# A change to a kernel

A Trainium2 kernel in raw Bass. Each change is traced through the code before it is run; then its result is given, and at the end why.

## The inputs

From the reference program:

~~~python
kernel_name = 'mk_vit_tower_postln_d2_tok_img1024_r4_90ddb8'
~~~

The reference program's inputs, by name, type and shape:

~~~text
x: float32 [64, 3, 128, 128]
L0_tok_Wp: float32 [256, 768]
L0_tok_b: float32 [256]
L0_attn_wq: float32 [256, 256]
L0_attn_wk: float32 [256, 256]
L0_attn_wv: float32 [256, 256]
L0_attn_wo: float32 [256, 256]
L0_ffn_w1: float32 [1024, 256]
L0_ffn_b1: float32 [1024]
L0_ffn_w2: float32 [256, 1024]
L0_ffn_b2: float32 [256]
L1_attn_Wq: float32 [16, 256, 64]
L1_attn_Wk: float32 [16, 256, 64]
L1_attn_Wv: float32 [16, 256, 64]
L1_attn_proj_w: float32 [256, 1024]
L1_attn_proj_b: float32 [256]
L1_ffn_Wg: float32 [8, 256]
L1_ffn_W1: float32 [8, 1024, 256]
L1_ffn_b1: float32 [8, 1024]
L1_ffn_Wo: float32 [256, 512]
L1_ffn_bo: float32 [256]
~~~

## The kernel

This version passes the check below. Parts that the changes do not touch are left out, as marked.

~~~python
from contextlib import ExitStack
import numpy as np
import concourse.bass as bass
from concourse import mybir
F32 = mybir.dt.float32
BF16 = mybir.dt.bfloat16
U32 = mybir.dt.uint32
ALU = mybir.AluOpType
ACT = mybir.ActivationFunctionType
AX = mybir.AxisListType
P = 128
IMAGES, TOK, DIM = 64, 64, 256
# ... lines 13 to 16 left out
DC = DIM // P
# ... lines 18 to 20 left out
VW = DK0 + 1
HID = 1024
HC = HID // P
HEADS1, DK1 = 16, 64
EXPERTS, FF = 8, 512
ROUND = 12582912.0
# ... lines 27 to 29 left out
def on(t, n):
    return not isinstance(t, int) or 0 <= t < n
def wait(eng, sem, value):
    if not isinstance(value, int) or value > 0:
        eng.wait_ge(sem, value)
def wait_apart(eng, sem, value):
    wait(eng, sem, value)
    eng.nop(nofuse=True)
def in_pairs(eng, step, n, apart=4):
    for t in range(apart):
        step(t, t % 2, t // 2)
    with eng.Fori(apart // 2, n // 2 - 1) as pair:
        step(2 * pair, 0, pair)
        step(2 * pair + 1, 1, pair)
    for t in (n - 2, n - 1):
        step(t, t % 2, n // 2 - 1)
# ... lines 46 to 51 left out
        ins = nc.tensor.matmul(out, sl, mh, start=False, stop=last and k == n - 1)
    return ins
def build(nc, A, out, upto=9):
    ctx = ExitStack()
    with ctx:
        def sb(name, shape, dt=F32, c=None):
            return (c or ctx).enter_context(nc.sbuf_tensor(name, shape, dt))
# ... lines 59 to 69 left out
        S = dict(sb=sb, ps=ps, sem=sem, h=h, ident=ident, ident_bf=ident_bf,
                 bn=bn, mv=mv, rstd=rstd, neg_half=neg_half)
        with ExitStack() as mlp:
            S.update(w1q=sb("w1q", [P, DC, HID], BF16, mlp), w2q=sb("w2q", [P, HC, DIM], BF16, mlp),
                     b1=sb("b1", [P, HC], F32, mlp), b2=sb("b2", [P, DIM], F32, mlp),
# ... lines 75 to 86 left out
def store_h(nc, S, out):
    stored = S["sem"]("stored")
    with nc.Block() as block:
        @block.sync
        def _(sp):
            sp.dma_start(out.rearrange("(t p) d -> p t d", p=P), S["h"][:, :, :]).then_inc(stored, 16)
            sp.wait_ge(stored, 16)
def embed_and_rotary_attention(nc, A, S):
# ... lines 95 to 97 left out
    N = TILES
    PT = N // 4
    with ExitStack() as c:
        def sb(name, shape, dt=F32):
            return S["sb"](name, shape, dt, c)
# ... lines 103 to 107 left out
        for name, n in (("wp", PC * DIM), ("wqkv", DC * 3 * DIM), ("wo", DC * DIM)):
            whole[name] = sb(name, [P, n])
            parts[name] = (sb(name + "_hi", [P, n], BF16), sb(name + "_lo", [P, n], BF16))
        w1f = sb("w1f", [P, DC * HID])
        w2f = sb("w2f", [P, HC * DIM])
# ... lines 113 to 124 left out
        hT_hi = sb("hT_hi", [P, DC * P], BF16)
        hT_lo = sb("hT_lo", [P, DC * P], BF16)
# ... lines 127 to 137 left out
        aT_hi = sb("aT_hi", [P, DC * P], BF16)
        aT_lo = sb("aT_lo", [P, DC * P], BF16)
# ... lines 140 to 168 left out
        def chunks(pair, n, k0=0):
# ... lines 170 to 178 left out
        with nc.Block() as block:
            @block.sync
            def _(sp):
# ... lines 182 to 185 left out
                for part in range(4):
# ... lines 187 to 193 left out
                    if part == 0:
                        for dst, name in ((w1f, "w1"), (w2f, "w2"), (S["b1"], "b1"), (S["b2"], "b2")):
                            sp.dma_start(dst[:, :], A[name]).then_inc(mlp_in, 16)
            @block.scalar
            def _(act):
# ... lines 199 to 207 left out
                def body(t, par, _):
# ... lines 209 to 241 left out
                in_pairs(act, body, N)
# ... lines 243 to 245 left out
            def _(pool):
# ... lines 247 to 253 left out
                for tile in range(2):
                    for b in range(2):
                        for half in range(2):
                            col = half * VW + DK0
                            nc.gpsimd.memset(vpair[tile][b][64 * half:64 * half + 64, :, col:col + 1],
# ... lines 259 to 261 left out
                def split(t, part):
                    src = patches[:, t - (part - part % 2) * PT, :]
                    wait(pool, emb_done, t)
                    nc.gpsimd.tensor_copy(x_hi[:, :], src).then_inc(x_split, 1)
                    wait_apart(pool, x_split, 2 * t + 1)
                    nc.gpsimd.tensor_tensor(x_lo[:, :], src, x_hi[:, :],
                                            ALU.subtract).then_inc(x_split, 1)
# ... lines 269 to 271 left out
                def norm(t):
                    wait(pool, var_ready, 2 * t + 2)
                    wait_apart(pool, ln_ready, t)
                    nc.gpsimd.tensor_scalar(rstd[:, :], mv[:, 1:2], EPS, None, ALU.add).then_inc(rstd_ready, 1)
# ... lines 276 to 281 left out
                for part in range(4):
                    pool.wait_ge(patches_in[part], 16)
                    if part == 0:
                        for t in (1, 2, 3):
                            split(t, 0)
                            save(t)
                            if t == 3:
                                pool.wait_ge(wmax_ready, 2)
                                nc.gpsimd.partition_all_reduce(wall[:, :], wmax[:, :], P,
                                                               bass.bass_isa.ReduceOp.max
                                                               ).then_inc(wall_ready, 1)
                                norm(0)
                    with pool.Fori(max(4, part * PT), (part + 1) * PT) as t:
# ... lines 295 to 300 left out
            def _(dve):
                dve.wait_ge(weights_in, 48)
                for n, name in enumerate(("wp", "wqkv", "wo")):
                    dve.wait_ge(w_hi, n + 1)
                    nc.vector.tensor_tensor(parts[name][1][:, :], whole[name][:, :], parts[name][0][:, :],
                                            ALU.subtract).then_inc(w_lo, 1)
                dve.wait_ge(consts_in, 16 * CONSTANTS)
                nc.vector.tensor_tensor(posb[:, :], posb[:, :], tokb[:, :], ALU.add).then_inc(setup_dve, 1)
                def largest(n):
                    nc.vector.tensor_reduce(wmax[:, n:n + 1], (w1f, w2f)[n][:, :], AX.X, ALU.max,
                                            apply_absolute_value=True).then_inc(wmax_ready, 1)
                def scales():
                    dve.wait_ge(wall_ready, 1)
                    nc.vector.tensor_scalar(S["wscale"][:, :], wall[:, :], 1e-6, 1.0 / 127.0,
                                            ALU.max, ALU.mult).then_inc(setup_dve, 1)
# ... lines 316 to 318 left out
                def quantise(n):
                    w, q = ((w1f, S["w1q"]), (w2f, S["w2q"]))[n]
                    nc.vector.tensor_scalar(w[:, :], w[:, :], winv[:, n:n + 1], ROUND,
                                            ALU.mult, ALU.add).then_inc(wq_round, 1)
                    dve.wait_ge(wq_round, n + 1)
                    nc.vector.tensor_scalar(q[:, :, :].rearrange("p a b -> p (a b)"), w[:, :], ROUND, None,
                                            ALU.subtract).then_inc(setup_dve, 1)
                def embedded(t):
# ... lines 327 to 329 left out
                    nc.vector.tensor_tensor(fresh[:, :], emb, posb[:, :], ALU.add).then_inc(h0_ready, 1)
                def normalise(t):
                    wait(dve, rstd_ready, 2 * t + 2)
                    nc.vector.tensor_scalar(h[:, t, :], h[:, t, :], mv[:, 0:1], rstd[:, 0:1],
                                            ALU.subtract, ALU.mult).then_inc(ln_ready, 1)
                    wait(dve, ln_ready, t + 1)
                    nc.vector.tensor_reduce(amax[:, bass.ds(t, 1)] if not isinstance(t, int) else amax[:, t:t + 1],
                                            h[:, t, :], AX.X, ALU.max,
                                            apply_absolute_value=True)
                def body(t, par, _):
                    if on(t - 2, N):
                        wait(dve, aT_hi_ready, t - 1)
                        wait(dve, wo_done, t - 2)
                        nc.vector.tensor_tensor(aT_lo[:, :], ps_t[:, 0:DIM], aT_hi[:, :],
                                                ALU.subtract).then_inc(aT_lo_ready, 1)
                    if on(t, N):
                        wait(dve, hT_hi_ready, t + 1)
                        wait(dve, v_done, t)
                        nc.vector.tensor_tensor(hT_lo[:, :], tr[:, :], hT_hi[:, :],
                                                ALU.subtract).then_inc(hT_lo_ready, 1)
                    if on(t - 1, N):
# ... lines 351 to 356 left out
                        nc.vector.tensor_tensor(shifted[:, :].rearrange("p (j a b) -> p j a b", j=4, b=TOK), s4,
                                                t3.unsqueeze(3).to_broadcast([P, 4, 4, TOK]),
                                                ALU.subtract).then_inc(shift_ready, 1)
                    if on(t - 2, N):
                        wait(dve, wo_done, t - 1)
                        wait(dve, h0_saved, t - 1)
                        nc.vector.tensor_tensor(h[:, t - 2, :], out0, h[:, t - 2, :],
                                                ALU.add).then_inc(res_ready, 1)
                    if on(t, N):
                        wait(dve, qk_done, t + 1)
                        nc.vector.tensor_tensor(rot_a[:, :].rearrange("p (s n) -> p s n", s=2), ps_qk,
                                                rope_c[:, :].rearrange("p (s n) -> p s n", s=2), ALU.mult)
# ... lines 369 to 371 left out
                        nc.vector.tensor_tensor(dst[:, :, :, 0], pair[:, :, :, 1], sgn[:, :, :, 0], ALU.mult)
                        nc.vector.tensor_tensor(dst[:, :, :, 1], pair[:, :, :, 0], sgn[:, :, :, 1],
                                                ALU.mult).then_inc(rot_parts, 1)
# ... lines 375 to 377 left out
                        nc.vector.tensor_tensor(s[:, :, 0:DK0], rot_a[:, :].rearrange("p (n d) -> p n d", d=DK0),
                                                rot_b[:, :].rearrange("p (n d) -> p n d", d=DK0),
                                                ALU.add).then_inc(rotated, 1)
# ... lines 381 to 387 left out
                    if on(t - 1, N):
# ... lines 389 to 397 left out
                        nc.vector.tensor_tensor(att[:, :].rearrange("p (a j d) -> p j a d", j=4, d=DK0),
# ... lines 399 to 401 left out
                                                ALU.mult).then_inc(att_ready, 1)
                    if on(t - 2, N):
                        normalise(t - 2)
                    if isinstance(t, int) and t in (0, 1, 2):
                        if t == 0:
                            dve.wait_ge(mlp_in, 64)
                        if t < 2:
                            largest(t)
                        else:
                            scales()
                            quantise(0)
                    elif isinstance(t, int) and t == 3:
                        quantise(1)
# ... lines 415 to 417 left out
                in_pairs(dve, body, N)
# ... lines 419 to 421 left out
            def _(pe):
# ... lines 423 to 426 left out
                def transposes(dst, src, n):
                    for k in range(n):
                        ins = nc.tensor.transpose(dst[:, k * P:(k + 1) * P], src[:, k * P:(k + 1) * P], ident[:, :])
                    return ins
# ... lines 431 to 444 left out
                def body(t, par, _):
# ... lines 446 to 449 left out
                    if on(t - 2, N):
                        wait(pe, att_ready, t - 1)
                        transposes(ps_t, att, DC).then_inc(aT_done, 1)
                    if on(t, N):
                        wait(pe, h0_ready, t + 1)
                        transposes(tr, fresh, DC).then_inc(hT_done, 1)
# ... lines 456 to 471 left out
                    if on(t, N):
                        for b in range(2):
                            for half in range(2):
                                col = 2 * DIM + half * P
                                ins = split_matmul(nc, ps_v[64 * half:64 * half + 64, b, :],
                                                   both(hT_hi, hT_lo, P, 64 * b, 64 * b + 64),
                                                   wqkv(col, col + P))
# ... lines 479 to 487 left out
                    if on(t - 1, N):
                        wait(pe, pT_a_ready, t)
                        wait(pe, pT_b_ready, t)
                        wait(pe, v_ready, t)
                        wait(pe, att_ready, t - 1)
                        for b in range(2):
                            tk = slice(64 * b, 64 * b + 64)
                            for pr in range(PAIRS):
                                ins = nc.tensor.matmul(ps_o[tk, pr * 2 * VW:(pr + 1) * 2 * VW], probsT[:, pr, tk],
                                                       vpair[1 - par][b][:, pr, :], start=True, stop=True)
                        ins.then_inc(pv_done, 1)
                pe.wait_ge(consts_in, 16 * CONSTANTS)
                pe.wait_ge(w_hi, 4)
                pe.wait_ge(w_lo, 3)
                pe.wait_ge(setup_pool, 9)
                embed(0)
                in_pairs(pe, body, N)
                body(N, 0, 0)
                body(N + 1, 1, 0)
def quantised_mlp(nc, A, S):
    h, w1q, w2q, b1, b2 = S["h"], S["w1q"], S["w2q"], S["b1"], S["b2"]
    bn, mv, rstd, neg_half, amax, wscale = (S["bn"], S["mv"], S["rstd"], S["neg_half"], S["amax"], S["wscale"])
    N = TILES
    CH = 4
    CHUNKS = N // CH
    W = CH * P
    with ExitStack() as c:
        def sb(name, shape, dt=F32):
            return S["sb"](name, shape, dt, c)
        def ps(name, shape, dt=F32):
            return S["ps"](name, shape, dt, c)
# ... lines 519 to 528 stand in the diff
        ps_f = ps("ps_f", [P, 4, 512])
# ... lines 530 to 537 stand in the diff
                for col, (ready, done) in ((scale_x, ("x_max", "x_all")), (scale_h, ("h_max", "h_all"))):
# ... lines 539 to 544 stand in the diff
                    nc.gpsimd.tensor_scalar(rstd[:, :], mv[:, 1:2], EPS, None, ALU.add).then_inc(s["mlp_rstd"], 1)
# ... lines 546 to 554 stand in the diff
                    nc.vector.tensor_reduce(col[:, 0:1], data, AX.X, ALU.max).then_inc(s[mx], 1)
                    dve.wait_ge(s[all_], 1)
                    nc.vector.tensor_scalar(col[:, 2:3], col[:, 1:2], 1e-6, 1.0 / 127.0,
                                            ALU.max, ALU.mult).then_inc(s[done], 1)
                    dve.wait_ge(s[done], 1)
                    nc.vector.reciprocal(col[:, 3:4], col[:, 2:3]).then_inc(s[done], 1)
                    nc.vector.tensor_tensor(col[:, 4:5], col[:, 2:3], wscale[:, w:w + 1],
                                            ALU.mult).then_inc(s[done], 1)
                    dve.wait_ge(s[done], 3)
# ... lines 564 to 606 stand in the diff
                    nc.vector.bn_aggr(mv[:, :], bn[:, :]).then_inc(s["mlp_var"], 1)
                def normalise(t):
                    wait(dve, s["mlp_rstd"], 2 * t + 2)
                    nc.vector.tensor_scalar(h[:, t, :], h[:, t, :], mv[:, 0:1], rstd[:, 0:1],
# ... lines 611 to 633 stand in the diff
                    nc.scalar.activation(hq[u][:, :, :], hidden[:, :, bass.ts(t, P)], ACT.Copy,
                                         bias=-ROUND).then_inc(s["hq_ready"], 1)
                lower(0, 0)
                lower(1, 1)
                with act.Fori(1, N // 2) as pair:
                    lower(2 * pair, 0)
# ... lines 640 to 646 stand in the diff
                        for k in range(DC):
                            ins = nc.tensor.transpose(ps_x[:, k, j * P:(j + 1) * P],
# ... lines 649 to 671 stand in the diff
                    down(2 * pair, 0)
                    down(2 * pair + 1, 1)
def cross_head_attention(nc, A, S):
    h, ident, ident_bf = S["h"], S["ident"], S["ident_bf"]
    bn, mv, rstd, neg_half = S["bn"], S["mv"], S["rstd"], S["neg_half"]
    MACRO = 2 * P
    M = TOKENS // MACRO
    GROUPS = MACRO // 4
    UNITS = M * 4
    UG = 16
    R = 3 * HEADS1 * DK1 // MACRO
    QKV = 3 * HEADS1 * DK1
    OC = HEADS1 * DK1 // P
    with ExitStack() as c:
        def sb(name, shape, dt=F32):
            return S["sb"](name, shape, dt, c)
        def ps(name, shape, dt=F32):
            return S["ps"](name, shape, dt, c)
        qkv = [sb(f"qkv{par}", [P, 3, GROUPS, HEADS1, 4]) for par in range(2)]
        w_hi, w_lo = sb("wqkv1_hi", [P, DC * QKV], BF16), sb("wqkv1_lo", [P, DC * QKV], BF16)
        wp_hi, wp_lo = sb("wp1_hi", [P, OC * DIM], BF16), sb("wp1_lo", [P, OC * DIM], BF16)
        stage = qkv[1][:, :, :, :, :].rearrange("p x g i t -> p (x g i t)")
        stage_w = stage[:, 0:DC * QKV].rearrange("p (kk n) -> p kk n", kk=DC)
        stage_p = stage[:, DC * QKV:DC * QKV + OC * DIM]
        def weights(n, w, p):
            if n == 3:
                return p
            w = w.rearrange("p (kk n) -> p kk n", kk=DC) if len(w.shape) == 2 else w
            return w[:, :, n * QKV // 3:(n + 1) * QKV // 3]
        mask = sb("mask1", [P, 512], BF16)
        mask_f = sb("mask1_f", [P, 512])
        bp = sb("bp", [P, DIM])
        hs = sb("hs", [P, 2, DIM])
        hT_hi = [sb(f"h1T_hi{u}", [P, DC, MACRO], BF16) for u in range(2)]
        hT_lo = [sb(f"h1T_lo{u}", [P, DC, MACRO], BF16) for u in range(2)]
# ... lines 707 to 715 left out
        ps_tr = ps("ps_tr1", [P, DC, MACRO])
# ... lines 717 to 721 left out
        ps_y = ps("ps_y1", [P, 512])
# ... lines 723 to 729 left out
        def rows(m):
            return h[:, 2 * m:2 * m + 2, :] if isinstance(m, int) else h[:, bass.ts(m, 2), :]
        def sequence(eng, body):
            body(0, 0)
            body(1, 1)
            with eng.Fori(1, M // 2 - 1) as pair:
# ... lines 736 to 739 left out
        with nc.Block() as block:
            @block.sync
            def _(sp):
# ... lines 743 to 748 left out
                with sp.Fori(0, TILES) as j:
                    sp.wait_ge(s["a1_norm"], j + 1)
                    sp.dma_start(S["h_rows"][bass.ts(j, P), :], h[:, j, :]).then_inc(s["h_out"], 16)
# ... lines 752 to 757 left out
            def _(act):
# ... lines 759 to 776 left out
                def body(m, par):
                    for u in range(4):
# ... lines 779 to 794 left out
                        if on(k - 1, UNITS):
# ... lines 796 to 798 left out
                            src = ps_o[:, :].rearrange("p (ca m two t) -> p two m ca t", ca=8, two=2, t=4)
                            half = slice(64 * ((u - 1) % 2), 64 * ((u - 1) % 2) + 64)
                            dst = oT_hi[:, :, half].rearrange("p m (ca pp t) -> p pp m ca t", pp=2, t=4)
                            for pp in range(2):
                                for ip in range(2):
                                    ins = nc.scalar.copy(dst[64 * ip:64 * ip + 64, pp], src[64 * pp:64 * pp + 64, ip])
# ... lines 805 to 821 left out
            def _(pool):
                def fetch(m):
# ... lines 824 to 827 left out
                    nc.gpsimd.tensor_tensor(rows(m), rows(m), bp[:, :].unsqueeze(1).to_broadcast([P, 2, DIM]),
                                            ALU.add).then_inc(s["hb_ready"], 1)
                def body(m, par):
                    for u in range(4):
# ... lines 832 to 834 left out
                        if on(k, UNITS):
                            wait(pool, s["a1_inv"], k + 1)
                            wait(pool, s["a1_pT_done"], k)
                            nc.gpsimd.tensor_tensor(normed[:, :].rearrange("p (a b) -> p a b", b=64),
                                                    probs[:, :].rearrange("p (a b) -> p a b", b=64),
                                                    inv[:, :].unsqueeze(2).to_broadcast([P, 8, 64]),
                                                    ALU.mult).then_inc(s["a1_normed"], 1)
                        if u % 2 and on(tile_index(m, u), TILES):
# ... lines 843 to 845 left out
                            nc.gpsimd.tensor_scalar(rstd[:, :], mv[:, 1:2], EPS, None,
                                                    ALU.add).then_inc(s["a1_rstd"], 1)
# ... lines 848 to 854 left out
            def _(dve):
                def low(n):
                    dve.wait_ge(s["a1_w_hi"], n + 1)
                    nc.vector.tensor_tensor(weights(n, w_lo[:, :], wp_lo[:, :]),
                                            weights(n, stage_w, stage_p),
                                            weights(n, w_hi[:, :], wp_hi[:, :]),
                                            ALU.subtract).then_inc(s["a1_w_lo"], 1)
                def transposed(m, par):
                    wait(dve, s["a1_hT_hi"], m + 1)
                    wait(dve, s["proj_done"], R * (m - 1))
                    nc.vector.tensor_tensor(hT_lo[par][:, :, :], ps_tr[:, :, :], hT_hi[par][:, :, :],
                                            ALU.subtract).then_inc(s["a1_hT_lo"], 1)
# ... lines 867 to 874 left out
                def body(m, par):
                    for u in range(4):
                        k = slot_index(m, u)
                        s3 = ps_s[:, :].rearrange("p (a b) -> p a b", b=64)
                        if on(k, UNITS):
# ... lines 880 to 883 left out
                            nc.vector.tensor_tensor(shifted[:, :].rearrange("p (a b) -> p a b", b=64), s3,
                                                    top[:, :].unsqueeze(2).to_broadcast([P, 8, 64]),
                                                    ALU.subtract).then_inc(s["a1_shift"], 1)
# ... lines 887 to 890 left out
                        if u % 2 and on(tile_index(m, u), TILES):
                            j = tile_index(m, u)
                            wait(dve, s["a1_out"], j + 1)
                            nc.vector.tensor_tensor(h[:, j, :], ps_y[:, 0:DIM], h[:, j, :],
                                                    ALU.add).then_inc(s["a1_res"], 1)
# ... lines 896 to 899 left out
                        if on(k, UNITS):
                            wait(dve, s["a1_probs"], k + 1)
                            nc.vector.tensor_reduce(sums[:, :], probs[:, :].rearrange("p (a b) -> p a b", b=64),
                                                    AX.X, ALU.add).then_inc(s["a1_sum"], 1)
# ... lines 904 to 908 left out
                        if on(k - 1, UNITS):
# ... lines 910 to 912 left out
                            src = ps_o[:, :].rearrange("p (ca m two t) -> p two m ca t", ca=8, two=2, t=4)
# ... lines 914 to 916 left out
                            for pp in range(2):
                                for ip in range(2):
                                    q = slice(64 * ip, 64 * ip + 64)
                                    ins = nc.vector.tensor_tensor(lo[q, pp], src[64 * pp:64 * pp + 64, ip],
                                                                  hi[q, pp], ALU.subtract)
# ... lines 922 to 932 left out
                        if u % 2 and on(tile_index(m, u), TILES):
                            j = tile_index(m, u)
                            wait(dve, s["a1_rstd"], 2 * j + 2)
                            nc.vector.tensor_scalar(h[:, j, :], h[:, j, :], mv[:, 0:1], rstd[:, 0:1],
                                                    ALU.subtract, ALU.mult).then_inc(s["a1_norm"], 1)
# ... lines 938 to 942 left out
            def _(pe):
                def transposes(m):
                    wait(pe, s["hs_ready"], m + 1)
                    wait(pe, s["a1_hT_lo"], m)
                    for j in range(2):
                        for kk in range(DC):
                            ins = nc.tensor.transpose(ps_tr[:, kk, j * P:(j + 1) * P],
                                                      hs[:, j, kk * P:(kk + 1) * P], ident[:, :])
                    ins.then_inc(s["a1_tr_done"], 1)
                def project(m, par, r):
# ... lines 953 to 959 left out
                    x = [(hT_hi[par][:, kk, :], hT_lo[par][:, kk, :]) for kk in range(DC)]
                    for a in range(2):
                        col = (2 * r + a) * P
                        w = [(w_hi[:, kk * QKV + col:kk * QKV + col + P], w_lo[:, kk * QKV + col:kk * QKV + col + P])
                             for kk in range(DC)]
                        ins = split_matmul(nc, ps_p[r % 2][:, a, :], w, x)
                    ins.then_inc(s["proj_done"], 1)
                def body(m, par):
                    prev = qkv[1 - par]
                    for u in range(4):
# ... lines 970 to 988 left out
                        if u % 2 and on(tile_index(m, u), TILES):
# ... lines 990 to 993 left out
                            split_matmul(nc, ps_y[:, 0:DIM],
# ... lines 995 to 1035 left out
def experts(nc, A, S, out):
    h, ident, ident_bf = S["h"], S["ident"], S["ident_bf"]
    bn, mv, rstd, neg_half = S["bn"], S["mv"], S["rstd"], S["neg_half"]
    N = TILES
# ... lines 1040 to 1042 left out
    WCOLS = DC * 2 * FF
# ... lines 1044 to 1048 left out
    with ExitStack() as c:
        def sb(name, shape, dt=F32, cc=c):
            return S["sb"](name, shape, dt, cc)
# ... lines 1052 to 1064 left out
        with ExitStack() as cg:
# ... lines 1066 to 1069 left out
            wg = gb("wg", [P, DC * E])
# ... lines 1071 to 1085 left out
            col = {n: gb("gc_" + n, [P, N]) for n in ("mx", "se", "cm", "v0", "v1", "slotf0", "slotf1", "hi0", "hi1",
# ... lines 1087 to 1093 left out
            ps_x = [S["ps"](f"ps_gx{u}", [P, 512], F32, cg) for u in range(2)]
# ... lines 1095 to 1099 left out
            with nc.Block() as block:
                @block.sync
                def _(sp):
                    sp.dma_start(wg[:, :], A["wg"]).then_inc(s["e_wg_in"], 16)
                    for dst, name in ((lower_f, "lower"), (b1f, "be"), (count, "count"), (row, "row"),
                                      (rank, "rank"), (tnum, "tnum"), (bo, "bo")):
                        src = A[name].rearrange("p (c n) -> p c n", c=2) if name == "tnum" else A[name]
                        sp.dma_start(dst[:], src).then_inc(s["e_consts"], 16)
# ... lines 1108 to 1120 left out
                def _(act):
                    act.dma_start(wo_f[:, :], A["wo2"]).then_inc(s["e_consts"], 16)
                    def fetch(n, u, _):
                        wait(act, s["g_trans"], n - 1)
                        nc.scalar.copy(hs[u][:, :].rearrange("p (t d) -> p t d", t=2),
                                       h[:, bass.ts(n, 2), :]).then_inc(s["g_fetch"], 1)
# ... lines 1127 to 1131 left out
                    in_pairs(act, fetch, N // 2)
# ... lines 1133 to 1146 left out
                def _(pool):
                    nc.gpsimd.memset(ones[:, :], 1.0)
                    nc.gpsimd.memset(ones3[:, :], 1.0).then_inc(s["g_pool"], 1)
                    for e in range(E):
                        pool.wait_ge(s["e_w_hi"], e + 1)
                        nc.gpsimd.tensor_tensor(w_lo[:, e, :], stage[:, e % RING, :], w_hi[:, e, :],
                                                ALU.subtract).then_inc(s["e_w_lo"], 1)
                    K = SLOT_TILES
                    for ch in range(2):
                        pool.wait_ge(s["g_hi"], ch + 1)
                        nc.gpsimd.tensor_tensor(hi1[ch][:, :, 0:K], hi1[ch][:, :, K:2 * K],
                                                tnum[:, ch, :].unsqueeze(2).to_broadcast([P, N, K]),
                                                ALU.mult).then_inc(s["g_hi_high"], 1)
                @block.tensor
                def _(pe):
                    pe.wait_ge(s["e_wg_in"], 16)
                    def transposes(n, u):
                        wait(pe, s["g_fetch"], n + 1)
                        wait(pe, s["g_hT"], n - 1)
                        for k in range(4):
                            ins = nc.tensor.transpose(ps_x[u][:, k * P:(k + 1) * P], hs[u][:, k * P:(k + 1) * P],
                                                      ident[:, :])
                        ins.then_inc(s["g_trans"], 1)
                    def logits(n, u, _):
# ... lines 1171 to 1173 left out
                        for j in range(2):
                            for k in range(DC):
                                ins = nc.tensor.matmul(ps_l[:, bass.ds(2 * n + j, 1), :].rearrange("p a e -> p (a e)"),
                                                       hT[u][:, (2 * j + k) * P:(2 * j + k + 1) * P],
                                                       wg[:, k * E:(k + 1) * E], start=k == 0, stop=k == DC - 1)
                        ins.then_inc(s["g_logit"], 1)
                    transposes(0, 0)
                    in_pairs(pe, logits, N // 2)
# ... lines 1182 to 1195 left out
                def _(dve):
# ... lines 1197 to 1201 left out
                    def transposed(n, u, _):
                        wait(dve, s["g_trans"], n + 1)
                        wait(dve, s["g_logit"], n - 1)
                        nc.vector.tensor_copy(hT[u][:, :], ps_x[u][:, :]).then_inc(s["g_hT"], 1)
                    in_pairs(dve, transposed, N // 2)
# ... lines 1207 to 1219 left out
                    for part in range(3):
                        src = b1f if part == 0 else b1r
                        nc.vector.tensor_copy(b1p[:, part, :], src[:, :]).then_inc(s["e_small"], 1)
                        small += 1
                        dve.wait_ge(s["e_small"], small)
                        if part < 2:
                            nc.vector.tensor_tensor(b1r[:, :], src[:, :], b1p[:, part, :],
                                                    ALU.subtract).then_inc(s["e_small"], 1)
# ... lines 1228 to 1230 left out
                    nc.vector.tensor_tensor(wo_lo[:, :], wo_f[:, :], wo_hi[:, :], ALU.subtract).then_inc(s["e_small"], 1)
# ... lines 1232 to 1283 left out
                    for ch in range(2):
# ... lines 1285 to 1290 left out
                        nc.vector.scalar_tensor_tensor(lo[:, :], hi[:, :], -float(P), sf, ALU.mult,
                                                       ALU.add).then_inc(s["g_lo"], 1)
# ... lines 1293 to 1322 left out
def slot_tiles(nc, S, c0, G):
    ident = S["ident"]
    n_tiles, FC = G["tiles"], G["fc"]
    with ExitStack() as c:
        def sb(name, shape, dt=F32):
            return S["sb"](name, shape, dt, c)
# ... lines 1329 to 1336 left out
        ps_x = S["ps"]("ps_ex", [P, DIM], F32, c)
# ... lines 1338 to 1340 left out
        ps_y = S["ps"]("ps_ey", [P, DIM], F32, c)
# ... lines 1342 to 1344 left out
        with nc.Block() as block:
            @block.gpsimd
            def _(pool):
                def step(i, u, pair):
                    wait(pool, s[f"m_x_in{u}"], 16 * pair)
                    nc.gpsimd.tensor_copy(index[u][:, :], G["source"][:, bass.ds(i, 1)]).then_inc(s["m_index"], 1)
# ... lines 1351 to 1357 left out
                def scatter(i, u, pair):
                    wait(pool, s[f"m_y_out{u}"], 16 * pair)
                    nc.gpsimd.tensor_copy(y_index[u][:, :], G["dest"][:, bass.ds(i, 1)]).then_inc(s["m_y_index"], 1)
# ... lines 1361 to 1370 left out
            def _(act):
                def high(i):
                    wait(act, s["m_xT_done"], i + 1)
                    wait(act, s["m_up"], i)
                    nc.scalar.copy(xT_hi[:, :], ps_x[:, :]).then_inc(s["m_xT_hi"], 1)
# ... lines 1376 to 1387 left out
            def _(dve):
                def low(i):
                    wait(dve, s["m_xT_hi"], i + 1)
                    nc.vector.tensor_tensor(xT_lo[:, :], ps_x[:, :], xT_hi[:, :],
                                            ALU.subtract).then_inc(s["m_xT_lo"], 1)
                def finish(i, u, pair):
                    wait(dve, s["m_down"], i + 1)
                    wait(dve, s[f"m_y_out{u}"], 16 * pair)
                    nc.vector.tensor_tensor(y[u][:, :], ps_y[:, :], G["bo"][:, :], ALU.add).then_inc(s["m_y"], 1)
                def step(i, u, pair):
# ... lines 1398 to 1400 left out
                    nc.vector.tensor_tensor(g[:, :], ps_a[:, :], sig[:, :], ALU.mult).then_inc(s["m_g"], 1)
# ... lines 1402 to 1406 left out
                    nc.vector.tensor_tensor(gT_lo[:, :], ps_g[:, :], gT_hi[:, :],
                                            ALU.subtract).then_inc(s["m_gT_lo"], 1)
# ... lines 1409 to 1412 left out
            def _(pe):
                def transposes(i, u, pair):
                    wait(pe, s[f"m_x_in{u}"], 16 * (pair + 1))
                    wait(pe, s["m_xT_lo"], i)
                    for k in range(DC):
                        ins = nc.tensor.transpose(ps_x[:, k * P:(k + 1) * P], x[u][:, k * P:(k + 1) * P], ident[:, :])
                    ins.then_inc(s["m_xT_done"], 1)
# ... lines 1420 to 1456 left out
def combine(nc, S, c0, out, y_rows, share):
    h = S["h"]
    N = TILES // 2
    with ExitStack() as c:
        def sb(name, shape, dt=F32):
            return S["sb"](name, shape, dt, c)
# ... lines 1463 to 1473 left out
        with nc.Block() as block:
            @block.scalar
            def _(act):
# ... lines 1477 to 1483 left out
            def _(pool):
                nc.gpsimd.memset(neg_half[:, :], -0.5)
                def step(n, u, pair):
                    wait(pool, s["c_var"], 2 * n + 2)
                    wait_apart(pool, s["c_final"], n - 1)
                    nc.gpsimd.tensor_scalar(rstd[u][:, :], mv[u][:, :, 1], EPS, None,
                                            ALU.add).then_inc(s["c_rstd"], 1)
# ... lines 1491 to 1495 left out
            def _(dve):
# ... lines 1497 to 1519 left out
                def finish(n, u, pair):
                    wait(dve, s["c_rstd"], 2 * n + 2)
                    wait(dve, s[f"c_out{u}"], 16 * pair)
                    for t in range(2):
                        ins = nc.vector.tensor_scalar(final[u][:, t, :], mixed[u][:, t, :], mv[u][:, t, 0:1],
                                                      rstd[u][:, t:t + 1], ALU.subtract, ALU.mult)
                    ins.then_inc(s["c_final"], 1)
# ... lines 1527 to 1529 left out
            def _(sp):
# ... lines 1531 to 1568 left out
def _layout(i):
    x = i["x"].reshape(IMAGES, 3, 8, 16, 8, 16).transpose(0, 2, 4, 3, 5, 1).reshape(TOKENS, PATCH)
    a = {
# ... lines 1572 to 1592 left out
        "b2": np.tile(i["L0_ffn_b2"][None], (P, 1)),
# ... lines 1594 to 1608 left out
~~~

## The check

Each version is built for the chip and then run in the instruction-level simulator with its race detector on. The run must end, and the outputs must be finite and agree with the reference within bounds. A version can fail by a data race, a semaphore race, a deadlock, NaN or inf, wrong values, a read of memory that it has not written, or a refusal by the build. The simulator fills memory that was never written with NaN and refuses most reads of bytes that still belong to an earlier tile.

## Change 1, to the kernel above

~~~diff
--- before.py
+++ after.py
@@ -519,10 +519,10 @@
         hidden = sb("hidden", [P, HC, TOKENS])
         rounding = sb("rounding", [P, CH * DIM])
         xq = sb("xq", [P, CH * DIM], BF16)
-        xqT = sb("xqT", [P, DC, W], BF16)
+        xqT = [sb(f"xqT{u}", [P, DC, W], BF16) for u in range(2)]
         hq = [sb(f"hq{u}", [P, HC, P], BF16) for u in range(2)]
         hmax = sb("hmax", [P, CHUNKS * 4])
-        biased = sb("biased", [P, DIM])
+        b2s = sb("b2s", [P, DIM])
         b1s = sb("b1s", [P, HC])
         scale_x, scale_h = sb("scale_x", [P, 5]), sb("scale_h", [P, 5])
         ps_x = ps("ps_x", [P, DC, W], BF16)
@@ -530,8 +530,14 @@
         ps_y = ps("ps_y", [P, 2, 512])
         s = {n: S["sem"](n) for n in (
             "x_max", "x_all", "x_scale", "xq_up", "xq_ready", "xT_done", "xqT_ready", "up_done", "gelu_ready",
-            "hmax_ready", "h_max", "h_all", "h_scale", "hq_up", "hq_ready", "down_done", "biased_ready",
+            "hmax_ready", "h_max", "h_all", "h_scale", "hq_up", "hq_ready", "down_done", "mlp_hb",
             "mlp_res", "mlp_var", "mlp_rstd", "mlp_norm")}
+        def quantise(eng, unit, n):
+            src = h[:, bass.ts(n, CH), :].rearrange("p t d -> p (t d)")
+            unit.tensor_scalar(rounding[:, :], src, scale_x[:, 3:4], ROUND, ALU.mult, ALU.add).then_inc(s["xq_up"], 1)
+            wait(eng, s["xq_up"], n + 1)
+            wait_apart(eng, s["xT_done"], n)
+            unit.tensor_scalar(xq[:, :], rounding[:, :], ROUND, None, ALU.subtract).then_inc(s["xq_ready"], 1)
         with nc.Block() as block:
             @block.gpsimd
             def _(pool):
@@ -539,6 +545,14 @@
                     pool.wait_ge(s[ready], 1)
                     nc.gpsimd.partition_all_reduce(col[:, 1:2], col[:, 0:1], P,
                                                    bass.bass_isa.ReduceOp.max).then_inc(s[done], 1)
+                    if col is scale_x:
+                        pool.wait_ge(s["x_scale"], 4)
+                        for n in (1, 2):
+                            quantise(pool, nc.gpsimd, n)
+                        with pool.Fori(3, CHUNKS) as n:
+                            quantise(pool, nc.gpsimd, n)
+                def add_bias(t):
+                    nc.gpsimd.tensor_tensor(h[:, t, :], h[:, t, :], b2s[:, :], ALU.add).then_inc(s["mlp_hb"], 1)
                 def root(t):
                     wait(pool, s["mlp_var"], 2 * t + 2)
                     wait_apart(pool, s["mlp_norm"], t)
@@ -546,9 +560,14 @@
                     wait(pool, s["mlp_rstd"], 2 * t + 1)
                     nc.gpsimd.tensor_tensor(rstd[:, :], rstd[:, :], neg_half[:, :],
                                             ALU.pow).then_inc(s["mlp_rstd"], 1)
+                pool.wait_ge(s["h_scale"], 4)
+                add_bias(0)
+                add_bias(1)
                 root(0)
-                with pool.Fori(1, N) as t:
+                with pool.Fori(1, N - 1) as t:
+                    add_bias(t + 1)
                     root(t)
+                root(N - 1)
             @block.vector
             def _(dve):
                 def scales(col, data, w, mx, all_, done):
@@ -564,43 +583,39 @@
                 scales(scale_x, amax[:, :], 0, "x_max", "x_all", "x_scale")
                 nc.vector.tensor_scalar(b1s[:, :], b1[:, :], scale_x[:, 4:5], None,
                                         ALU.mult).then_inc(s["x_scale"], 1)
-                def quantise(n):
-                    src = h[:, bass.ts(n, CH), :].rearrange("p t d -> p (t d)")
-                    nc.vector.tensor_scalar(rounding[:, :], src, scale_x[:, 3:4], ROUND,
-                                            ALU.mult, ALU.add).then_inc(s["xq_up"], 1)
-                    wait(dve, s["xq_up"], n + 1)
-                    wait(dve, s["xT_done"], n)
-                    nc.vector.tensor_scalar(xq[:, :], rounding[:, :], ROUND, None,
-                                            ALU.subtract).then_inc(s["xq_ready"], 1)
-                def gather(n):
+                def gather(n, u):
                     wait(dve, s["xT_done"], n + 1)
-                    wait(dve, s["up_done"], HC * n)
-                    nc.vector.tensor_copy(xqT[:, :, :], ps_x[:, :, :]).then_inc(s["xqT_ready"], 1)
+                    wait(dve, s["up_done"], HC * (n - 1))
+                    nc.vector.tensor_copy(xqT[u][:, :, :], ps_x[:, :, :]).then_inc(s["xqT_ready"], 1)
                 def largest(n):
                     for f in range(0, HC, 2):
                         wait(dve, s["gelu_ready"], HC * n + f + 2)
                         col = n * 4 + f // 2
                         nc.vector.tensor_reduce(hmax[:, bass.ds(col, 1)], hidden[:, f:f + 2, bass.ts(n, W)],
                                                 AX.XY, ALU.max, apply_absolute_value=True).then_inc(s["hmax_ready"], 1)
-                quantise(0)
-                gather(0)
-                with dve.Fori(0, CHUNKS - 1) as n:
-                    quantise(n + 1)
-                    gather(n + 1)
+                quantise(dve, nc.vector, 0)
+                gather(0, 0)
+                def chunk(n, u, _):
+                    if on(n + 1, CHUNKS):
+                        gather(n + 1, 1 - u)
                     largest(n)
-                largest(CHUNKS - 1)
+                in_pairs(dve, chunk, CHUNKS, 2)
                 dve.wait_ge(s["hmax_ready"], 4 * CHUNKS)
                 scales(scale_h, hmax[:, :], 1, "h_max", "h_all", "h_scale")
+                nc.vector.tensor_scalar(b2s[:, :], b2[:, :], scale_h[:, 4:5], None,
+                                        ALU.mult).then_inc(s["h_scale"], 1)
                 def quantise_hidden(t):
                     v = hidden[:, :, bass.ts(t, P)]
                     nc.vector.tensor_scalar(v, v, scale_h[:, 3:4], ROUND, ALU.mult, ALU.add).then_inc(s["hq_up"], 1)
                 def finish(t, u):
                     wait(dve, s["down_done"], t + 1)
-                    nc.vector.tensor_tensor(biased[:, :], ps_y[:, u, 0:DIM], b2[:, :],
-                                            ALU.add).then_inc(s["biased_ready"], 1)
-                    wait(dve, s["biased_ready"], t + 1)
-                    nc.vector.scalar_tensor_tensor(h[:, t, :], biased[:, :], scale_h[:, 4:5], h[:, t, :],
+                    wait_apart(dve, s["mlp_hb"], t + 1)
+                    nc.vector.scalar_tensor_tensor(h[:, t, :], ps_y[:, u, 0:DIM], scale_h[:, 4:5], h[:, t, :],
                                                    ALU.mult, ALU.add).then_inc(s["mlp_res"], 1)
+                    if on(t + 2, N):
+                        quantise_hidden(t + 2)
+                    if on(t - 1, N):
+                        normalise(t - 1)
                     wait_apart(dve, s["mlp_res"], t + 1)
                     nc.vector.bn_stats(bn[:, :], h[:, t, :]).then_inc(s["mlp_var"], 1)
                     wait_apart(dve, s["mlp_var"], 2 * t + 1)
@@ -611,23 +626,25 @@
                                             ALU.subtract, ALU.mult).then_inc(s["mlp_norm"], 1)
                 quantise_hidden(0)
                 quantise_hidden(1)
-                with dve.Fori(0, N // 2 - 1) as pair:
-                    for u in range(2):
-                        t = 2 * pair + u
-                        finish(t, u)
-                        quantise_hidden(t + 2)
-                        normalise(t)
-                for t in (N - 2, N - 1):
-                    finish(t, t % 2)
-                    normalise(t)
+                finish(0, 0)
+                finish(1, 1)
+                with dve.Fori(1, N // 2 - 1) as pair:
+                    finish(2 * pair, 0)
+                    finish(2 * pair + 1, 1)
+                finish(N - 2, 0)
+                finish(N - 1, 1)
+                normalise(N - 1)
             @block.scalar
             def _(act):
                 act.wait_ge(s["x_scale"], 4)
-                with act.Fori(0, CHUNKS) as n:
+                def gelus(n):
                     for f in range(HC):
                         act.wait_ge(s["up_done"], n * HC + f + 1)
                         nc.scalar.activation(hidden[:, f, bass.ts(n, W)], ps_f[:, f % 4, :], ACT.Gelu,
                                              bias=b1s[:, f:f + 1], scale=scale_x[:, 4:5]).then_inc(s["gelu_ready"], 1)
+                gelus(0)
+                with act.Fori(1, CHUNKS) as n:
+                    gelus(n)
                 def lower(t, u):
                     wait(act, s["hq_up"], t + 1)
                     wait(act, s["down_done"], t - 1)
@@ -640,7 +657,7 @@
                     lower(2 * pair + 1, 1)
             @block.tensor
             def _(pe):
-                def up(n):
+                def transposes(n):
                     wait(pe, s["xq_ready"], n + 1)
                     wait(pe, s["xqT_ready"], n)
                     for j in range(CH):
@@ -649,23 +666,25 @@
                                                       xq[:, j * DIM + k * P:j * DIM + (k + 1) * P],
                                                       S["ident_bf"][:, :])
                     ins.then_inc(s["xT_done"], 1)
+                def up(n, u, _):
                     wait(pe, s["xqT_ready"], n + 1)
                     for f in range(HC):
                         wait(pe, s["gelu_ready"], n * HC + f - 3)
                         for k in range(DC):
-                            ins = nc.tensor.matmul(ps_f[:, f % 4, :], w1q[:, k, f * P:(f + 1) * P], xqT[:, k, :],
-                                                   start=k == 0, stop=k == DC - 1)
+                            ins = nc.tensor.matmul(ps_f[:, f % 4, :], w1q[:, k, f * P:(f + 1) * P],
+                                                   xqT[u][:, k, :], start=k == 0, stop=k == DC - 1)
                         ins.then_inc(s["up_done"], 1)
+                        if f == 3 and on(n + 1, CHUNKS):
+                            transposes(n + 1)
                 def down(t, u):
                     wait(pe, s["hq_ready"], t + 1)
-                    wait(pe, s["biased_ready"], t - 1)
+                    wait(pe, s["mlp_res"], t - 1)
                     for f in range(HC):
                         ins = nc.tensor.matmul(ps_y[:, u, 0:DIM], hq[u][:, f, :], w2q[:, f, :],
                                                start=f == 0, stop=f == HC - 1)
                     ins.then_inc(s["down_done"], 1)
-                up(0)
-                with pe.Fori(1, CHUNKS) as n:
-                    up(n)
+                transposes(0)
+                in_pairs(pe, up, CHUNKS, 2)
                 down(0, 0)
                 down(1, 1)
                 with pe.Fori(1, N // 2) as pair:
~~~

### Trace

1. The diff, hunk by hunk.
- Buffers: `xqT` becomes two tiles `xqT0/1`; `biased` becomes `b2s`; semaphore `biased_ready` becomes `mlp_hb`. One `rounding` and one `xq` remain.
- Shared `quantise(eng, unit, n)`: writes `rounding`, increments `xq_up`, waits, writes `xq`, increments `xq_ready`.
- Pool: after the first all-reduce it waits for `x_scale` 4, then runs `quantise` for n = 1 to 7. Later it runs `add_bias`, interleaved with `root`.
- Vector: only `quantise(0)` stays there. `gather` takes a parity, chunks go through `in_pairs(..., 2)`, `b2s` is formed, and `finish` is reordered with `normalise(t - 1)`.
- Scalar: first `gelus` trip peeled.
- Tensor: `transposes` split out of `up` and issued at f == 3; `down` waits on `mlp_res`.

2. Sizes. TOKENS is 64 * 64 = 4096, so TILES = N = 32, CHUNKS = 8, W = 512, HC = 8. `xqT` grows by 2 * 512 * 2 = 2048 bytes per partition. `hidden` is 128 KiB and `h` 32 KiB; `rounding`, both weights and the `hq` pair are 4 KiB each, as is the new `xqT` pair; the visible rest is a few KiB. The sum is near 186 KiB against about 208 KiB, so space is no concern.

3. New operands on Pool. `quantise` and `add_bias` touch `h`, `rounding`, `xq`, `scale_x` and `b2s`, all in SBUF. No PSUM operand reaches GpSimd. `ps_y` is read by Vector only, as the single PSUM tensor of `scalar_tensor_tensor`. Legal on those grounds.

4. The `x_scale` count. `scales` increments it at `col[:, 2:3]`, at the reciprocal and at `col[:, 4:5]`: 3. The `b1s` instruction makes 4. Pool's all-reduce increments `x_all`, not `x_scale`. So `pool.wait_ge(s["x_scale"], 4)` passes as soon as `b1s` completes.

5. Vector's next work after `b1s` is `quantise(dve, nc.vector, 0)`: `unit.tensor_scalar(rounding[:, :], ...)`, a write of 1024 fp32 per partition; then wait `xq_up` 1; then `wait_apart(eng, s["xT_done"], 0)`, whose `value > 0` test drops the wait and leaves only the nop; then a read of `rounding` into `xq`.

6. Pool's next work after the wait is `quantise(pool, nc.gpsimd, 1)`. Its first instruction is also `tensor_scalar(rounding[:, :], ...)`. Question: what orders this write after Vector's chunk 0 write and read of the same bytes? Inside `quantise`, `wait(eng, s["xq_up"], n + 1)` and `wait_apart(eng, s["xT_done"], n)` both stand after that first write. Before it stands only `x_scale` >= 4, which Vector raises before its chunk 0 quantising. The `xT_done` 1 wait would imply `xq_ready` 1, hence the read being over, but it guards only the second instruction of n = 1.

7. Could engine order help? In the removed code `quantise(n)` and `quantise(n + 1)` were both on Vector, with `gather(n)` and its wait for `xT_done` n + 1 between them. The Trainium skill's architecture page says engines run their own instruction streams in parallel and meet only through semaphores, and that unsynchronised access to the same memory is a hazard. Vector and Pool are different engines here, and `rounding` is one tile without parity. The two writes, and Pool's write against Vector's read, are unordered. Both are released at the same event, so they also overlap in time: Vector starts its write right after `b1s`, and Pool starts on that increment.

8. The semaphore side. Vector waits `xq_up` >= 1. Its own write gives +1, and Pool's first write gives +1 with nothing between them. Either increment can meet the wait, so Vector may read `rounding` holding chunk 1 or a mixture. Pool's wait for 2 needs both. This is a semaphore race too, but it follows from the same missing order, and the conflicting accesses to `rounding` come before the increments they carry.

9. n = 2 writes `rounding` after n = 1 on one Pool queue, with no wait or drain in between that covers the read of n = 1. The `xq` write for n waits `xT_done` n, so the earlier transposes have read `xq`. The conflict between the two engines is confined to chunk 0 against chunk 1.

10. `xqT` and `ps_x`. `gather(n, u)` waits `up_done` 8(n - 1), which is `up(n - 2)` finished, the last reader of that parity. For n = 1 the value is 0 and slot 1 is unused. `transposes(n + 1)` waits `xqT_ready` n + 1, so `gather(n)` has emptied `ps_x`. Middle trip n = 3: `transposes(4)` waits `xq_ready` 5 and `xqT_ready` 4. The last trip, n = 7, issues none because `on(8, 8)` is false. Trips 0, 1, Fori 1 to 2, then 6 and 7 cover all eight.

11. Possible cycle: `gather(n + 1)` needs `transposes(n + 1)`, issued after f = 3 of `up(n)`. `up(n)` needs `gelu_ready` 8n + f - 3 at most, and Gelu depends only on `up_done` and `b1s`. `largest(n)` comes after the gather on Vector, and `up` does not wait on it. No cycle.

12. The down phase. `h_scale` reaches 4 only with `b2s`, so `add_bias` reads a written `b2s`. `finish(t)` waits `mlp_hb` t + 1; Pool issues `add_bias(t)` before `root(t - 1)`, with 0 and 1 up front and `add_bias(31)` in the trip t = 30. `normalise(t - 1)` precedes `bn_stats(t)` on Vector, whose increment `bn_aggr(t)` waits for, so `mv` is not rewritten early, and `root(t)` waits `mlp_norm` t. `down(t)` waits `mlp_res` t - 1, the read of `ps_y[:, u]` by tile t - 2. The algebra h + b2*s + y*s matches the old (y + b2)*s + h. This part closes.

13. Weighing. The conflict on `rounding` lies on every schedule: no printed wait separates Pool's first write for chunk 1 from Vector's chunk 0 write and read. It occurs at the start of the phase, before any wrong value could be compared. The double-sourced `xq_up` wait is the runner-up, reached slightly later. The forecast is a data race on `rounding`.

Verdict before the run: it fails with a data race (chance of passing: 4 in 100).

### Result

The version failed with a data race.

~~~text
RaceCondition: Single-core race (core 0)
WRITE(rounding) without proper synchronization with prior op WRITE(rounding) which is DVE instruction #562, but this WRITE is only synchronized with DVE instructions through #561.
Prior Instruction I-2309 : DVE TensorScalarPtr out=[dt.float32@rounding_set:[[1024, 128], [1, 1024]]] in=[dt.float32@h_set:[[8192, 128], [1, 1024]], dt.float32@scale_x_set+3:[[5, 128], [1, 1]], 12582912] op0=AluOpType.mult reverse0=False op1=AluOpType.add reverse1=False apply_transpose=False is_tensor_scalar_addr=False is_scalar_tensor_tensor=False is_tensor_tensor_scan=False negate_second_output=False  update:S[xq_up]++1
Current Instruction I-2223 :  PL TensorScalarPtr wait:S[x_scale]>=4 out=[dt.float32@rounding_set:[[1024, 128], [1, 1024]]] in=[dt.float32@h_set+1024:[[8192, 128], [1, 1024]], dt.float32@scale_x_set+3:[[5, 128], [1, 1]], 12582912] op0=AluOpType.mult reverse0=False op1=AluOpType.add reverse1=False apply_transpose=False is_tensor_scalar_addr=False is_scalar_tensor_tensor=False is_tensor_tensor_scan=False negate_second_output=False  update:S[xq_up]++1
~~~

## Trying a fix

Step 6 found it: PL I-2223 is chunk 1's `rounding` write, held only by `x_scale` >= 4, which reaches DVE #561; I-2309, DVE #562, is chunk 0's write. The shared `quantise` must wait for `xq_ready` n before its first write, covering every chunk.

~~~diff
--- before.py
+++ after.py
@@ -534,4 +534,5 @@
             "mlp_res", "mlp_var", "mlp_rstd", "mlp_norm")}
         def quantise(eng, unit, n):
+            wait(eng, s["xq_ready"], n)
             src = h[:, bass.ts(n, CH), :].rearrange("p t d -> p (t d)")
             unit.tensor_scalar(rounding[:, :], src, scale_x[:, 3:4], ROUND, ALU.mult, ALU.add).then_inc(s["xq_up"], 1)
~~~

For n = 1 the wait needs Vector's read of `rounding` to have ended; for later n, Pool's own. Pool's `xq_up` and `xq_ready` increments then follow those already counted, so the double-sourced counts close too. For n = 0 no wait is emitted. No cycle arises: chunk n - 1 needs only `xT_done` n - 1, from transposes issued earlier. No space is added. The remaining risk is a second fault hidden in the reordered down phase. Chance of passing: 87 in 100.

The patched version passed the check.

The run confirms that no race on `rounding` is left in the simulator; it was not run on a chip. The wait cures the fault and keeps the split. It gives up Pool's start alongside Vector's chunk 0. From n = 2 it makes Pool wait for its own last read of `rounding`. "Needs only `xT_done` n - 1" is false: chunk n - 1 also waits for `xq_up` n and `xq_ready` n - 1, without a cycle.

## Why change 1 failed

The rule is on the Trainium skill's architecture page: engines run in parallel and only semaphores order them. Before the change every `quantise` ran on Vector, and `gather(n)` stood between two of them with its wait for `xT_done` n + 1, which Tensor raises only after its wait for `xq_ready` n + 1: that ordered each reuse of the single tile.

The values on a chip could be wrong: Vector could turn chunk 1 values, or a mixture, into `xq` for chunk 0. This was not run on a chip. Arbitration over the shared port pair could hold one instruction back, but it would not put Vector's read before Pool's write.

The trace in hindsight. The forecast before the first run was right, and step 6 decided it; the count in step 4 holds. Step 7's "so they also overlap in time" says more than the code shows: nothing orders the two writes, but that does not make them overlap.

The second fault, in step 8, is `xq_up` raised by both engines while Vector waits for 1. No run reported it. The patched version does not have it: Pool's first `xq_up` increment now follows `xq_ready` 1, by which time Vector's wait has been met.

The pass supports steps 10 to 12 (`xqT` slots, no cycle, the bias moved into `h`) in the simulator only, and no run tested those hunks alone. Step 2's total rests partly on buffers that were not printed.

To carry over. When a loop on one engine is split so that another engine takes over later trips, check each buffer that both engines use at the handover: the new engine's first write needs a wait, placed before it, that is met only after the old engine's last access to those bytes, directly or through a chain of waits. A wait on an earlier setup semaphore does not cover that access.
